# Start-up waits for the near-trace weights moved on the tensor and scalar engines, with unused step names dropped

A Trainium2 kernel in raw Bass, reviewed for correctness before it was run.

## The reference

~~~python
import numpy as np
import jax
import jax.numpy as jnp
def _softmax(x, axis=-1):
    return jax.nn.softmax(x, axis=axis)
def _gelu(x):
    return jax.nn.gelu(x, approximate=True)
def _silu(x):
    return jax.nn.silu(x)
def _sigmoid(x):
    return jax.nn.sigmoid(x)
def _layernorm(x, axis=-1, eps=1e-05):
    m = jnp.mean(x, axis=axis, keepdims=True)
    v = jnp.var(x, axis=axis, keepdims=True)
    return (x - m) / jnp.sqrt(v + eps)
def _scatter_add(tgt, idx, src, axis=0):
    return tgt.at[idx].add(src)
def _segment_sum(src, seg, n):
    return jax.ops.segment_sum(src, seg, n)
kernel_name = 'mk_cond_resid_d2_seqx_r4_dddb3f'
def setup_inputs(seed: int=0):
    np.random.seed(seed)
    _w = jnp.asarray
    def _rec_inputs():
        import jax
        import jax.numpy as jnp
        _rk = jax.random.key(seed)
        x = 7.22e-05 + 1 * jax.random.normal(jax.random.fold_in(_rk, 1), (16, 256, 256), jnp.float32)
        _lenS = 256 - jax.random.randint(jax.random.fold_in(_rk, 7), (16,), 0, max(1, 256 // 4) + 1, jnp.int32)
        _lenS2 = 256 - jax.random.randint(jax.random.fold_in(_rk, 8), (16,), 0, max(1, 256 // 4) + 1, jnp.int32)
        fside_BxSxS_0 = 4.13588e-05 + 0.999923 * jax.random.normal(jax.random.fold_in(_rk, 11), (16, 256, 256), jnp.float32)
        itok_B_18_1004 = jax.random.randint(jax.random.fold_in(_rk, 12), (16,), 18, 1005, jnp.int32)
        condB_tauraws = -5.74692 + 0.777674 * jax.random.normal(jax.random.fold_in(_rk, 13), (16,), jnp.float32)
        cond_256 = -0.000235209 + 0.019331 * jax.random.normal(jax.random.fold_in(_rk, 14), (16, 64), jnp.float32)
        condB_bn2 = jnp.zeros((16,), jnp.float32)
        cond_1024 = -4.10585e-05 + 0.0199478 * jax.random.normal(jax.random.fold_in(_rk, 16), (16, 256), jnp.float32)
        return (x, fside_BxSxS_0, itok_B_18_1004, condB_tauraws, cond_256, condB_bn2, cond_1024)
    x, fside_BxSxS_0, itok_B_18_1004, condB_tauraws, cond_256, condB_bn2, cond_1024 = _rec_inputs()
    def _L0_cond_setup():
        import jax, jax.numpy as jnp
        import numpy as np
        B, L1, L2, DIN, DOUT, H = (8, 256, 256, 256, 256, 16)
        DH = DOUT // H
        SCALE = 1.0 / np.sqrt(DH).astype(np.float32)
        key = jax.random.key(seed)
        ks = jax.random.split(key, 13)
        s = 0.02
        return {'seq1': jax.random.normal(ks[0], (B, L1, DIN), jnp.float32), 'seq2': jax.random.normal(ks[1], (B, L2, DIN), jnp.float32), 'seq_len1': jax.random.randint(ks[2], (B,), 1, L1 + 1, jnp.int32), 'Wq': jax.random.normal(ks[3], (DIN, DOUT), jnp.float32) * s, 'bq': jnp.zeros((DOUT,), jnp.float32), 'Wk': jax.random.normal(ks[4], (DIN, DOUT), jnp.float32) * s, 'bk': jnp.zeros((DOUT,), jnp.float32), 'Wv': jax.random.normal(ks[5], (DIN, DOUT), jnp.float32) * s, 'bv': jnp.zeros((DOUT,), jnp.float32), 'Wo': jax.random.normal(ks[6], (DOUT, DOUT), jnp.float32) * s, 'bo': jnp.zeros((DOUT,), jnp.float32), 'b_prev': jax.random.normal(ks[7], (1, 1, DIN), jnp.float32) * s, 'b_self': jax.random.normal(ks[8], (1, 1, DIN), jnp.float32) * s}
    _L0_cond_all = _L0_cond_setup()
    _L0_cond_in = {k: v for k, v in _L0_cond_all.items() if k in ('Wq', 'bq', 'Wk', 'bk', 'Wv', 'bv', 'Wo', 'bo', 'b_prev', 'b_self')}
    del _L0_cond_all
    def _L1_cond_setup():
        import jax, jax.numpy as jnp
        import numpy as np
        import math
        B, T, E, D = (4, 512, 256, 4)
        def _tau_init(t):
            a = 0.1 ** (1.0 / max(t - 1, 1))
            tt = -math.log(max(a, 1e-10))
            return math.log(math.exp(tt) - 1 + 1e-10)
        def causal_ema(b, tau_raw):
            alpha = jnp.exp(-jax.nn.softplus(tau_raw)).astype(b.dtype)
            def step(h, bt):
                h = alpha * h + bt
                return (h, h)
            h0 = jnp.zeros((b.shape[0], b.shape[2]), b.dtype)
            _, hs = jax.lax.scan(step, h0, jnp.swapaxes(b, 0, 1))
            return jnp.swapaxes(hs, 0, 1)
        key = jax.random.key(seed)
        ks = jax.random.split(key, 10)
        s = 0.02
        return {'x': jax.random.normal(ks[0], (B, T, E), jnp.float32), 'tau_ctx': jnp.float32(_tau_init(max(T // 2, 4))), 'tau_raws': jnp.array([_tau_init(max(T // 2 ** i, 2)) for i in range(D)], jnp.float32), 'Wg': jax.random.normal(ks[1], (E, 2 * E), jnp.float32) * s, 'bg': jnp.full((E,), -0.5, jnp.float32), 'Wn1': jax.random.normal(ks[2], (E // 4, E), jnp.float32) * s, 'bn1': jnp.zeros((E // 4,), jnp.float32), 'Wn2': jax.random.normal(ks[3], (D, E // 4), jnp.float32) * s, 'bn2': jnp.zeros((D,), jnp.float32), 'blend': jax.random.normal(ks[4], (D, E), jnp.float32) * s, 'Wsoma': jax.random.normal(ks[5], (E, E), jnp.float32) * s, 'bsoma': jnp.zeros((E,), jnp.float32), 'Wtemp': jax.random.normal(ks[6], (E, E), jnp.float32) * s, 'btemp': jnp.zeros((E,), jnp.float32), 'Wout': jax.random.normal(ks[7], (E, E), jnp.float32) * s, 'gamma': jnp.ones((E,), jnp.float32), 'beta': jnp.zeros((E,), jnp.float32)}
    _L1_cond_all = _L1_cond_setup()
    _L1_cond_in = {k: v for k, v in _L1_cond_all.items() if k in ('tau_ctx', 'Wg', 'bg', 'Wn1', 'bn1', 'Wsoma', 'bsoma', 'Wtemp', 'btemp', 'Wout', 'gamma', 'beta')}
    del _L1_cond_all
    return {'x': x, 'fside_BxSxS_0': fside_BxSxS_0, 'itok_B_18_1004': itok_B_18_1004, 'condB_tauraws': condB_tauraws, 'cond_256': cond_256, 'condB_bn2': condB_bn2, 'cond_1024': cond_1024, 'L0_cond_Wq': _L0_cond_in['Wq'], 'L0_cond_bq': _L0_cond_in['bq'], 'L0_cond_Wk': _L0_cond_in['Wk'], 'L0_cond_bk': _L0_cond_in['bk'], 'L0_cond_Wv': _L0_cond_in['Wv'], 'L0_cond_bv': _L0_cond_in['bv'], 'L0_cond_Wo': _L0_cond_in['Wo'], 'L0_cond_bo': _L0_cond_in['bo'], 'L0_cond_b_prev': _L0_cond_in['b_prev'], 'L0_cond_b_self': _L0_cond_in['b_self'], 'L1_cond_tau_ctx': _L1_cond_in['tau_ctx'], 'L1_cond_Wg': _L1_cond_in['Wg'], 'L1_cond_bg': _L1_cond_in['bg'], 'L1_cond_Wn1': _L1_cond_in['Wn1'], 'L1_cond_bn1': _L1_cond_in['bn1'], 'L1_cond_Wsoma': _L1_cond_in['Wsoma'], 'L1_cond_bsoma': _L1_cond_in['bsoma'], 'L1_cond_Wtemp': _L1_cond_in['Wtemp'], 'L1_cond_btemp': _L1_cond_in['btemp'], 'L1_cond_Wout': _L1_cond_in['Wout'], 'L1_cond_gamma': _L1_cond_in['gamma'], 'L1_cond_beta': _L1_cond_in['beta']}
def reference(x, fside_BxSxS_0, itok_B_18_1004, condB_tauraws, cond_256, condB_bn2, cond_1024, L0_cond_Wq, L0_cond_bq, L0_cond_Wk, L0_cond_bk, L0_cond_Wv, L0_cond_bv, L0_cond_Wo, L0_cond_bo, L0_cond_b_prev, L0_cond_b_self, L1_cond_tau_ctx, L1_cond_Wg, L1_cond_bg, L1_cond_Wn1, L1_cond_bn1, L1_cond_Wsoma, L1_cond_bsoma, L1_cond_Wtemp, L1_cond_btemp, L1_cond_Wout, L1_cond_gamma, L1_cond_beta):
    import jax
    import jax.numpy as jnp
    def _L0_cond_ref(seq1, seq2, seq_len1, Wq, bq, Wk, bk, Wv, bv, Wo, bo, b_prev, b_self):
        import jax, jax.numpy as jnp
        import numpy as np
        B, L1, L2, DIN, DOUT, H = (8, 256, 256, 256, 256, 16)
        DH = DOUT // H
        SCALE = 1.0 / np.sqrt(DH).astype(np.float32)
        b, l1, _ = seq1.shape
        l2 = seq2.shape[1]
        query = seq2 + b_self
        key = jnp.concatenate([seq1 + b_prev, seq2 + b_self], 1)
        value = jnp.concatenate([seq1, seq2], 1)
        q = (query @ Wq + bq).reshape(b, l2, H, DH).transpose(0, 2, 1, 3)
        k = (key @ Wk + bk).reshape(b, l1 + l2, H, DH).transpose(0, 2, 1, 3)
        v = (value @ Wv + bv).reshape(b, l1 + l2, H, DH).transpose(0, 2, 1, 3)
        score_prev = jnp.einsum('bhqd,bhkd->bhqk', q, k[:, :, :l1]) * SCALE
        score_self = (q * k[:, :, l1:]).sum(-1, keepdims=True) * SCALE
        mask = jnp.arange(l1)[None, :] < seq_len1[:, None]
        score_prev = jnp.where(mask[:, None, None, :], score_prev, -jnp.inf)
        score = jnp.concatenate([score_prev, score_self], -1)
        weights = jax.nn.softmax(score, axis=-1)
        attn = jnp.einsum('bhqk,bhkd->bhqd', weights[..., :-1], v[:, :, :l1])
        attn = attn + weights[..., -1:] * v[:, :, l1:]
        attn = attn.transpose(0, 2, 1, 3).reshape(b, l2, H * DH)
        return attn @ Wo + bo
    def _L1_cond_ref(x, tau_ctx, tau_raws, Wg, bg, Wn1, bn1, Wn2, bn2, blend, Wsoma, bsoma, Wtemp, btemp, Wout, gamma, beta):
        import jax, jax.numpy as jnp
        import numpy as np
        import math
        B, T, E, D = (4, 512, 256, 4)
        def _tau_init(t):
            a = 0.1 ** (1.0 / max(t - 1, 1))
            tt = -math.log(max(a, 1e-10))
            return math.log(math.exp(tt) - 1 + 1e-10)
        def causal_ema(b, tau_raw):
            alpha = jnp.exp(-jax.nn.softplus(tau_raw)).astype(b.dtype)
            def step(h, bt):
                h = alpha * h + bt
                return (h, h)
            h0 = jnp.zeros((b.shape[0], b.shape[2]), b.dtype)
            _, hs = jax.lax.scan(step, h0, jnp.swapaxes(b, 0, 1))
            return jnp.swapaxes(hs, 0, 1)
        ctx = causal_ema(x, tau_ctx)
        gate_in = jnp.concatenate([x, ctx], axis=-1)
        wg = jax.nn.sigmoid(jnp.einsum('btc,ec->bte', gate_in, Wg) + bg)
        gated = x * wg
        h1 = jax.nn.gelu(jnp.einsum('btc,hc->bth', x, Wn1) + bn1, approximate=False)
        mod = 0.5 + jax.nn.sigmoid(jnp.einsum('bth,dh->btd', h1, Wn2) + bn2)
        traces = jax.vmap(lambda tau, m: causal_ema(gated * m[..., None], tau))(tau_raws, jnp.moveaxis(mod, -1, 0))
        blend_w = jax.nn.softmax(blend, axis=0)
        temporal = jnp.einsum('dbtc,dc->btc', traces, blend_w)
        gate = jax.nn.sigmoid(jnp.einsum('btc,ec->bte', temporal, Wtemp) + btemp)
        soma = jax.nn.gelu(jnp.einsum('btc,ec->bte', x, Wsoma) + bsoma, approximate=False)
        out = jnp.einsum('btc,ec->bte', soma * gate, Wout)
        mu = out.mean(-1, keepdims=True)
        var = out.var(-1, keepdims=True)
        return (out - mu) / jnp.sqrt(var + 1e-05) * gamma + beta
    x = x + _L0_cond_ref(x, fside_BxSxS_0, itok_B_18_1004, L0_cond_Wq, L0_cond_bq, L0_cond_Wk, L0_cond_bk, L0_cond_Wv, L0_cond_bv, L0_cond_Wo, L0_cond_bo, L0_cond_b_prev, L0_cond_b_self)
    x = x + _L1_cond_ref(x, L1_cond_tau_ctx, condB_tauraws, L1_cond_Wg, L1_cond_bg, L1_cond_Wn1, L1_cond_bn1, cond_256, condB_bn2, cond_1024, L1_cond_Wsoma, L1_cond_bsoma, L1_cond_Wtemp, L1_cond_btemp, L1_cond_Wout, L1_cond_gamma, L1_cond_beta)
    return x
_drawn_inputs = setup_inputs
def setup_inputs(seed=0):
    import zlib
    import numpy as np
    out = dict(_drawn_inputs(seed))
    spreads = {'condB_bn2': (0.0, 2.0),
     'L0_cond_bq': (0.0, 0.8),
     'L0_cond_bk': (0.0, 2.0),
     'L0_cond_bv': (0.0, 0.1),
     'L0_cond_bo': (0.0, 0.1),
     'L1_cond_bg': (-0.5, 0.6),
     'L1_cond_bn1': (0.0, 2.0),
     'L1_cond_bsoma': (0.0, 0.1),
     'L1_cond_btemp': (0.0, 0.33),
     'L1_cond_gamma': (1.0, 0.2),
     'L1_cond_beta': (0.0, 0.1)}
    factors = {'fside_BxSxS_0': 8.0,
     'condB_tauraws': 8.0,
     'cond_256': 8.0,
     'cond_1024': 64.0,
     'L0_cond_Wq': 8.0,
     'L0_cond_Wk': 8.0,
     'L0_cond_b_prev': 8.0,
     'L0_cond_b_self': 8.0,
     'L1_cond_Wn1': 8.0}
    for name, (base, spread) in spreads.items():
        noise = np.random.default_rng([zlib.crc32(name.encode()), seed]).standard_normal(out[name].shape)
        drawn = base * np.exp(spread * noise) if base else spread * noise
        out[name] = jnp.asarray(drawn.astype(out[name].dtype))
    for name, factor in factors.items():
        out[name] = (out[name] * factor).astype(out[name].dtype)
    return out
~~~

## The kernel before

This version passed the check below.

Parts that the change does not touch are left out, as marked.

~~~python
from contextlib import ExitStack
import numpy as np
import concourse.bass as bass
from concourse import mybir
ALU = mybir.AluOpType
ACT = mybir.ActivationFunctionType
AX = mybir.AxisListType
F32 = mybir.dt.float32
BF16 = mybir.dt.bfloat16
F32R = mybir.dt.float32r
I32 = mybir.dt.int32
P = 128
B, T, E, H = 16, 256, 256, 16
DH = E // H
NB = E // P
D = 16
HID = 64
CH = 8
NCH = T // CH
NEAR_AT = (5, 6, 8, 11, 13, 15, 16, 17)
SB = 4
SCALE = 1.0 / float(np.sqrt(DH))
EPS = 1e-5
MASKED = -1e30
TOP_BITS = -(1 << 12)
KROWS = 96
PARTS = ((0, 0), (0, 1), (1, 0), (1, 1), (0, 2), (2, 0))
FIRST, LOOP_FIRST, PAIRS, LAST = -1, 5, (B - 2 - 5) // 2, B + 2
STEPS = 32
M_AT = 1
A_AT = 22
A_NOW = STEPS - A_AT
class Step:
# ... lines 34 to 45 left out
    def before(self, c):
        return self.k is None and self.c < c
    def is_number(self, c):
        return self.k is None and self.c == c
def iterations(eng, body, before):
    for c in range(FIRST, LOOP_FIRST):
        if c in before:
            before[c]()
        body(Step(None, c))
    with eng.Fori(0, PAIRS) as k:
        body(Step(k, LOOP_FIRST))
        body(Step(k, LOOP_FIRST + 1))
    for c in range(LOOP_FIRST + 2 * PAIRS, LAST + 1):
        body(Step(None, c))
class Signal:
    def __init__(self, sem, per=1):
# ... lines 62 to 72 left out
class Banks:
# ... lines 74 to 78 left out
    def wait_free(self, eng, name, i):
# ... lines 80 to 82 left out
        while True:
# ... lines 84 to 89 left out
            if (i + lag).valid():
                return wait(eng, signal, i + lag, nth)
DVE_WQ, DVE_BIAS, DVE_WK, DVE_MASK, DVE_SP1, DVE_SP2, DVE_EXP, DVE_BLEND, DVE_DECAY, DVE_DONE = (
    3, 7, 10, 15, 16, 17, 22, 27, 34, 37)
ACT_DONE, POOL_DONE, POOL_NEAR = 7, 12, 44
def build(nc, d, out):
    ctx = ExitStack()
    with ctx:
        def sb(name, shape, dt=F32):
            return ctx.enter_context(nc.sbuf_tensor(name, shape, dt))
        def two(name, shape, dt=F32):
            return [sb(f"{name}{p}", shape, dt) for p in range(2)]
        def psum(name, shape):
            return ctx.enter_context(nc.psum_tensor(name, shape, F32))
        def sem(name):
            return ctx.enter_context(nc.semaphore(name))
# ... lines 106 to 138 left out
        mask_dram = nc.dram_tensor("mask_scratch", (B, T), BF16, kind="Internal").ap()
# ... lines 140 to 197 left out
        loaded_1st, loaded_2nd, loaded_3rd, loaded_4th = (sem("loaded_" + n) for n in ("1st", "2nd", "3rd", "4th"))
        set_dve, set_act, set_pe, set_pool = (sem(n) for n in ("set_dve", "set_act", "set_pe", "set_pool"))
        mask_stored = sem("mask_stored")
        pe_passed, dve_passed, pool_passed, sp_passed = (sem(n + "_passed") for n in ("pe", "dve", "pool", "sp"))
# ... lines 202 to 207 left out
        NQ, NK, NM, NX = 16 * len(PARTS), 16 * (len(PARTS) + 1), 16 * 3, 16 * 2
# ... lines 209 to 269 left out
        def _(sp_eng):
# ... lines 271 to 287 left out
            load_x(Step(None, 1))
            sp_eng.wait_ge(set_dve, DVE_MASK)
            sp_eng.dma_start(mask_dram, mask_rows[:, :]).then_inc(mask_stored, 16)
            def body(i):
                b = i + 1
                if b.valid() and not i.before(1):
# ... lines 294 to 321 left out
                b = i
                if b.valid():
                    wait(sp_eng, top_t_ready, b)
                    for n in range(3):
                        sp_eng.dma_start(q_stack[b.par][KROWS + 1 + n:KROWS + 2 + n, :, :],
                                         top_t[16 * n:16 * n + 16, :]).then_inc(max_stacked[b.par], 16)
            iterations(sp_eng, body, {0: load_rest})
            for p in range(2):
                sp_eng.wait_ge(stored[p], 16 * (B // 2))
        @block.tensor
        def _(pe):
            mm, tr = nc.tensor.matmul, nc.tensor.transpose
            def product(dst, lhs, rhs, kbs, start=True):
                for k in kbs:
                    last = mm(dst, lhs(k), rhs(k), start=(k == kbs[0]), stop=(k == kbs[-1]))
                return last
            def blk(n):
                return slice(P * n, P * n + P)
            pe.wait_ge(loaded_1st, LOADED_1ST)
            for n, (w, c) in enumerate(((wq, "b_self"), (wk, "b_prev"), (wk, "b_self"))):
                for e in range(NB):
                    last = product(o_psum[0][:, 2 * n + e:2 * n + e + 1], lambda k: w[:, k, blk(e)],
                                   lambda k: col(c, k), (0, 1))
            last.then_inc(set_pe, 1)
            pe.wait_ge(set_dve, DVE_WQ)
            def blend_by_trace():
                pe.wait_ge(set_dve, DVE_BLEND)
                for e in range(NB):
                    last = tr(o_psum[1][:, blk(e)], blend_8[:, e, :, :].rearrange("p r d -> p (r d)"), ident[:, :])
                last.then_inc(set_pe, 1)
            def stacks_ready():
                pe.wait_ge(set_pool, POOL_DONE)
                pe.wait_ge(loaded_3rd, LOADED_3RD)
            def decays_ready():
                pe.wait_ge(set_dve, DVE_DECAY + 1)
                pe.wait_ge(loaded_4th, LOADED_4TH)
            def near_weights_ready():
                pe.wait_ge(set_dve, DVE_DONE)
                pe.wait_ge(set_pool, POOL_NEAR)
                pe.wait_ge(set_act, ACT_DONE)
            def projected(name, done, b, weights, rows, i):
                side.wait_free(pe, name, i)
                ps = side.bank(name)
                for e in range(NB):
                    last = product(ps[:, 256 * e:256 * e + 256], lambda k: weights[:, k, blk(e)],
                                   rows, range(NB))
                last.then_inc(done.sem, 1)
            def product3(dst, lhs, rhs, cols):
                (lt, lr), (rt, rr) = lhs, rhs
                for k in range(NB):
                    for n, (a, b) in enumerate(((lt, rr), (lr, rt), (lt, rt))):
                        last = mm(dst, cols(a, k), b[:, k, :], start=(k == 0 and n == 0), stop=(k == NB - 1 and n == 2))
                return last
            def split_product(name, done, lhs, rhs, i):
                side.wait_free(pe, name, i)
                for n in range(NB):
                    last = product3(side.bank(name)[:, 256 * n:256 * n + 256], lhs, rhs, lambda a, k: a[:, k, blk(n)])
                last.then_inc(done.sem, 1)
            def natural(name, done, rows, weights, i):
                side.wait_free(pe, name, i)
                ps = side.bank(name)
                for t in range(NB):
                    last = product(ps[:, 256 * t:256 * t + 256], lambda k: rows[:, k, blk(t)],
                                   lambda k: weights[:, k, :], (0, 1))
                last.then_inc(done.sem, 1)
            def flipped(name, done, src, i):
                side.wait_free(pe, name, i)
                ps = side.bank(name)
                for a in range(NB):
                    for c in range(NB):
                        last = tr(ps[:, 256 * a + P * c:256 * a + P * c + P], src[:, c, blk(a)], ident[:, :])
                last.then_inc(done.sem, 1)
            def slot(h):
                return h % 8 * NB + h // 8
            def max_scores(b, h, i):
                if h == 0:
                    wait_dma(pe, q_stacked, b, NQ)
                    wait_dma(pe, k_stacked, b, NK)
                score.wait_free(pe, f"m{h}", i)
                ps = score.bank(f"m{h}")
                for t in range(NB):
                    last = mm(ps[:, 256 * t:256 * t + 256], q_stack[b.par][0:KROWS + 1, slot(h), blk(t)],
                              k_stack[b.par][0:KROWS + 1, slot(h), :], start=True, stop=True)
                last.then_inc(pe_max.sem, 1)
            def attend_scores(b, h, i):
                if h == 0:
                    wait_dma(pe, max_stacked, b, NM)
                score.wait_free(pe, f"a{h}", i)
                ps = score.bank(f"a{h}")
                for k in range(NB):
                    last = mm(ps[:, 256 * k:256 * k + 256], k_stack[b.par][0:KROWS + 4, slot(h), blk(k)],
                              q_stack[b.par][0:KROWS + 4, slot(h), :], start=True, stop=True)
                last.then_inc(pe_score.sem, 1)
            def attend_values(b, g):
                wait(pe, probs_ready, b, 4 * g + 4)
                if g == 0:
                    wait(pe, v_ready, b)
                if g % 2 == 0:
                    wait(pe, o_ready, b + -1, g // 2 + 1)
                for k in range(NB):
                    for j in range(4):
                        h = 4 * g + j
                        last = mm(o_psum[g // 2][32 * j:32 * j + 32, 256 * (g % 2):256 * (g % 2) + 256],
                                  v_ones[b.par][:, k, h, :], probs[:, h % 8, k, :], start=(k == 0), stop=(k == NB - 1))
                last.then_inc(pe_av.sem, 1)
            def near(b, n, i):
                if n == 0:
                    wait(pe, mod_chain, b)
                side.wait_free(pe, f"near{n}", i)
                w = NCH * (CH - n)
                rhs = mod_stack[:, :].rearrange("p (j r) -> p j r", r=CH)[:, :, 0:CH - n]
                for c in range(NB):
                    last = mm(side.bank(f"near{n}")[:, w * c:w * c + w], near_w[:, n, blk(c)], rhs, start=True, stop=True)
                last.then_inc(pe_near.sem, 1)
            def body(i):
                bp, bm, bt, bx, bz = i + 1, i, i + -1, i + -2, i + -3
                for u in range(STEPS):
                    if u < H - A_NOW and bt.valid():
                        attend_scores(bt, A_NOW + u, i)
                    if M_AT <= u < M_AT + H and bm.valid():
                        max_scores(bm, u - M_AT, i)
                    if u >= A_AT and bm.valid():
                        attend_scores(bm, u - A_AT, i)
                    if u in (0, 1) and bx.valid():
                        if u == 0:
                            wait(pe, ctx_ready, bx)
                            side.wait_free(pe, "wg", i)
                        last = product(side.bank("wg")[:, 256 * u:256 * u + 256], lambda k: wg[:, k, blk(u)],
                                       lambda k: x1t[bx.par][:, k, :] if k < NB else ctx_t[:, k - NB, :],
                                       range(2 * NB))
                        if u == 1:
                            last.then_inc(pe_wg.sem, 1)
                    if u == 2 and bp.valid():
                        wait(pe, x2_split, bp)
                        split_product("q", pe_q, wq_parts, x2_parts, i)
                    if u == 3 and bt.valid():
                        attend_values(bt, 2)
                    if u == 4 and bp.valid():
                        wait(pe, x_split, bp)
                        if i.first():
                            pe.wait_ge(set_dve, DVE_WK)
                        split_product("k", pe_k, wk_parts, x_parts, i)
                    if u == 4 and bx.valid():
                        wait(pe, gated_ready, bx)
                        flipped("gn", pe_gn, gated, i)
                    if u == 7 and bt.valid():
                        attend_values(bt, 3)
                    if u == 9 and bt.valid():
                        wait(pe, o_ready, bt)
                        for t in range(NB):
                            side.wait_free(pe, f"on{t}", i)
                            for g in range(4):
# ... lines 474 to 503 left out
                    if u == 15 and bp.valid():
                        if i.first():
                            pe.wait_ge(loaded_2nd, LOADED_2ND)
                            pe.wait_ge(set_dve, DVE_MASK)
                        split_product("vs", pe_vs, x2_parts, wv_parts, i)
                    if u == 16 and bt.valid():
# ... lines 510 to 523 left out
                    if u == 19 and bm.valid():
                        wait(pe, top_chain, bm)
                        side.wait_free(pe, "nm", i)
                        passed_by(pe, pe_passed)
                        for t in range(NB):
                            last = tr(side.bank("nm")[0:3 * H, P // 2 * t:P // 2 * t + P // 2].bitcast(BF16),
                                      top_part[:, t, :, :].rearrange("p n h -> p (n h)"), ident_b[:, :])
                        last.then_inc(pe_nm.sem, 1)
                    if u == 20 and bx.valid():
                        projected("soma", pe_soma, bx, wsoma, lambda k: x1t[bx.par][:, k, :], i)
                    if u == 21 and bx.valid():
                        wait(pe, temporal_ready, bx)
                        projected("gate", pe_gate, bx, wtemp, lambda k: temporal[:, k, :], i)
                    if u == 21 and bp.valid():
                        split_product("ks", pe_ks, wk_parts, x2_parts, i)
                    if u == 21 and i.is_number(0):
                        blend_by_trace()
                    if u == 23 and bx.valid():
                        flipped("x1n", pe_x1n, x1t[bx.par], i)
                    if u == 24 and bt.valid():
                        wait(pe, mod_ready, bt)
                        side.wait_free(pe, "modn", i)
                        passed_by(pe, pe_passed)
                        for t in range(NB):
                            last = tr(side.bank("modn")[:, D * t:D * t + D], mod[0:D, blk(t)], ident[0:D, 0:D])
                        last.then_inc(pe_modn.sem, 1)
                    if u == 25 and bp.valid():
                        wait(pe, self_prod_ready, bp)
                        flipped("prn", pe_prn, self_prod, i)
                    if u == 27 and bm.valid():
                        attend_values(bm, 0)
                    if u == 28 and bx.valid():
                        wait(pe, mixed_ready, bx)
                        natural("out", pe_out, mixed, wout, i)
                    if u == 31 and bm.valid():
                        attend_values(bm, 1)
            iterations(pe, body, {0: stacks_ready, 1: decays_ready, 2: near_weights_ready})
        def halves(bank):
            return bank[:, :].rearrange("p (n t) -> p n t", n=NB)
        def over_blocks(row):
            return row[:, :].unsqueeze(1).to_broadcast([P, NB, E])
        @block.scalar
        def _(act):
            fn = nc.scalar.activation
            done = [0]
            def mark(ins):
                done[0] += 1
                ins.then_inc(set_act, 1)
            def decays():
                act.wait_ge(set_dve, DVE_SP1)
                mark(fn(sp_u[:, :], sp_t[:, :], ACT.Exp))
                act.wait_ge(set_dve, DVE_SP2)
                mark(fn(sp_t[:, :], sp_u[:, :], ACT.Ln))
                act.wait_ge(set_dve, DVE_EXP)
                mark(fn(sp_u[:, 0:1], sp[:, D + 1:D + 2], ACT.Exp, scale=-1.0))
                mark(fn(pow_col[:, :], c_dist, ACT.Exp, scale=neg_sp[:, 0:1]))
                mark(fn(far_out[:, :, :], c_out_e, ACT.Exp, scale=neg_sp[:, 0:1]))
                mark(fn(far_in[:, :, :], far_in[:, :, :], ACT.Exp, scale=-1.0))
                mark(fn(blend_t[:, :, :], blend_t[:, :, :], ACT.Exp))
                assert done[0] == ACT_DONE
            def near_weights_made():
                act.wait_ge(set_pool, POOL_NEAR)
            act.wait_ge(set_dve, DVE_BIAS)
            def attend(b, h):
                wait(act, pe_score, b, h + 1)
                if h >= 8:
                    wait(act, pe_av, b, (h - 8) // 4 + 1)
                else:
                    wait(act, pe_av, b + -1, h // 4 + 3)
                fn(probs[:, h % 8, :, :], halves(score.bank(f"a{h}")), ACT.Exp).then_inc(probs_ready.sem, 1)
            def body(i):
                bp, bm, bt, bx, bz = i + 1, i, i + -1, i + -2, i + -3
                for u in range(STEPS):
                    if u < H - A_NOW and bt.valid():
                        attend(bt, A_NOW + u)
                    if u >= A_AT and bm.valid():
                        attend(bm, u - A_AT)
                    if u == 2 and bx.valid():
                        wait(act, pe_wg, bx)
                        for e in range(NB):
                            last = fn(gate_g[:, e, :], halves(side.bank("wg"))[:, e, :], ACT.Tanh,
                                      bias=half_b[:, e:e + 1], scale=0.5)
                        last.then_inc(gate_g_ready.sem, 1)
                    if u == 3 and bp.valid():
                        wait(act, pe_q, bp)
                        wait_dma(act, q_stacked, bp + -1, NQ)
                        for e in range(NB):
                            last = fn(qf[:, e, :], halves(side.bank("q"))[:, e, :], ACT.Identity,
                                      bias=bias_q[:, e:e + 1], scale=SCALE)
                        last.then_inc(q_ready.sem, 1)
                        wait(act, q_ready, bp)
                        fn(q_part[0][:, :, :], qf[:, :, :], ACT.Copy).then_inc(q_high.sem, 1)
                    if u == 5 and bp.valid():
                        wait(act, pe_k, bp)
                        wait_dma(act, k_stacked, bp + -1, NK)
                        for e in range(NB):
                            last = fn(kf[:, e, :], halves(side.bank("k"))[:, e, :], ACT.Identity,
                                      bias=bias_kp[:, e:e + 1])
                        last.then_inc(k_ready.sem, 1)
                        wait(act, k_ready, bp)
                        fn(k_part[0][:, :, :], kf[:, :, :], ACT.Copy).then_inc(k_high.sem, 1)
                    if u == 5 and bx.valid():
                        wait(act, pe_gn, bx)
                        fn(gated_n[:, :, :], halves(side.bank("gn")), ACT.Copy).then_inc(gated_n_ready.sem, 1)
                    if u == 5 and bp.valid():
                        wait(act, q_res_ready, bp)
                        fn(q_part[1][:, :, :], q_res[:, :, :], ACT.Copy).then_inc(q_mid.sem, 1)
                    if u == 17 and bt.valid():
                        wait(act, pe_h1, bt)
                        fn(hid[0:HID, :], side.bank("h1")[0:HID, 0:T], ACT.Gelu,
                           bias=col("bn1")[0:HID, :]).then_inc(hid_ready.sem, 1)
                    if u in (1, 8) and bt.valid():
                        n = u // 8
                        wait(act, pe_av, bt, 2 * n + 2)
                        if n == 0:
                            wait(act, pe_on, bt + -1)
                        fn(o_t[:, 2 * n:2 * n + 2, :], halves(o_psum[n]), ACT.Copy).then_inc(o_ready.sem, 1)
                    if u == 21 and bx.valid():
                        wait(act, pe_soma, bx)
                        wait(act, mixed_ready, bx + -1)
                        for e in range(NB):
                            last = fn(soma[:, e, :], halves(side.bank("soma"))[:, e, :], ACT.Gelu,
                                      bias=col("bsoma", e))
                        last.then_inc(soma_ready.sem, 1)
                    if u == 19 and bt.valid():
                        wait(act, pe_mod, bt)
                        fn(mod_th[:, :], side.bank("mod")[:, 0:T], ACT.Tanh, bias=half_b[:, 4:5],
                           scale=0.5).then_inc(mod_th_ready.sem, 1)
                    if u == 10 and bp.valid():
                        wait(act, k_res_ready, bp)
                        fn(k_part[1][:, :, :], k_res[:, :, :], ACT.Copy).then_inc(k_mid.sem, 1)
                    if u == 12 and bt.valid():
                        wait(act, pe_at, bt)
                        fn(attn_t[:, :, :], halves(side.bank("at")), ACT.Copy).then_inc(attn_t_ready.sem, 1)
                    if u == 13 and bx.valid():
                        wait(act, pe_y, bx)
                        fn(far_n[:, :, :], halves(side.bank("y")), ACT.Copy).then_inc(far_n_ready.sem, 1)
                    if u == 20 and bm.valid():
                        wait(act, pe_nm, bm)
                        wait_dma(act, max_stacked, bm + -1, NM)
                        fn(top_t[:, :], side.bank("nm")[0:3 * H, 0:P].bitcast(BF16), ACT.Copy)\
                            .then_inc(top_t_ready.sem, 1)
                    if u == 21 and bm.valid():
                        wait(act, top_chain, bm, 3)
                        fn(self_p[:, :, :], self_diff[:, :, :], ACT.Exp).then_inc(self_p_ready.sem, 1)
                    if u == 22 and bx.valid():
                        wait(act, pe_gate, bx)
                        for e in range(NB):
                            last = fn(gate_t[:, e, :], halves(side.bank("gate"))[:, e, :], ACT.Tanh,
                                      bias=half_b[:, 2 + e:3 + e], scale=0.5)
                        last.then_inc(gate_t_ready.sem, 1)
            iterations(act, body, {0: decays, 2: near_weights_made})
        @block.vector
        def _(dve):
            v = nc.vector
            done = [0]
            def step(ins):
                done[0] += 1
                ins.then_inc(set_dve, 1)
                dve.wait_ge(set_dve, done[0])
            def at(mark):
                assert done[0] == mark, (done[0], mark)
            def split_weights(parts, whole):
                step(v.tensor_scalar(top_bits[:, :, :].bitcast(I32), whole[:, :, :].bitcast(I32), TOP_BITS, None,
                                     ALU.bitwise_and))
                step(v.tensor_copy(parts[0][:, :, :], top_bits[:, :, :]))
                step(v.tensor_tensor(parts[1][:, :, :], whole[:, :, :], top_bits[:, :, :], ALU.subtract))
            def split_x(parts, whole, done_, b):
                v.tensor_scalar(top_bits[:, :, :].bitcast(I32), whole[:, :, :].bitcast(I32), TOP_BITS, None,
                                ALU.bitwise_and).then_inc(done_.sem, 1)
                wait(dve, done_, b, 1)
                v.tensor_copy(parts[0][:, :, :], top_bits[:, :, :]).then_inc(done_.sem, 1)
                v.tensor_tensor(parts[1][:, :, :], whole[:, :, :], top_bits[:, :, :],
                                ALU.subtract).then_inc(done_.sem, 1)
                wait(dve, done_, b)
            dve.wait_ge(loaded_1st, LOADED_1ST)
            split_weights(wq_parts, wq)
            at(DVE_WQ)
            wait_dma(dve, x_in, Step(None, 0), NX)
            split_x(x2_parts, x2t, x2_split, Step(None, 0))
            dve.wait_ge(set_pe, 1)
            step(v.tensor_tensor(bias_q[:, :], o_psum[0][:, 0:2], cols[:, 0:2], ALU.add))
            step(v.tensor_scalar(bias_q[:, :], bias_q[:, :], SCALE, None, ALU.mult))
            step(v.tensor_tensor(bias_kp[:, :], o_psum[0][:, 2:4], cols[:, 2:4], ALU.add))
            step(v.tensor_tensor(bias_ks[:, :], o_psum[0][:, 4:6], cols[:, 2:4], ALU.add))
            at(DVE_BIAS)
            split_weights(wk_parts, wk)
            at(DVE_WK)
# ... lines 712 to 716 left out
            at(DVE_MASK)
            dve.wait_ge(set_pool, POOL_DONE)
            def decays():
                dve.wait_ge(loaded_3rd, LOADED_3RD)
                step(v.scalar_tensor_tensor(sp_t[:, :], taus[:, :], -1.0, taus[:, :], ALU.mult, ALU.min))
                at(DVE_SP1)
                dve.wait_ge(set_act, 1)
                step(v.tensor_scalar(sp_u[:, :], sp_u[:, :], 1.0, None, ALU.add))
                at(DVE_SP2)
                dve.wait_ge(set_act, 2)
                step(v.scalar_tensor_tensor(sp[:, :], taus[:, :], 0.0, sp_t[:, :], ALU.max, ALU.add))
                step(v.tensor_scalar(neg_sp[:, :], sp[:, D:D + 1], -1.0, None, ALU.mult))
# ... lines 729 to 734 left out
            def blend_softmax():
                dve.wait_ge(set_act, ACT_DONE)
                step(v.reduce_sum(blend_s[:, :], blend_t[:, :, :], AX.X))
                step(v.reciprocal(blend_s[:, :], blend_s[:, :]))
# ... lines 739 to 751 left out
            def blend_made():
# ... lines 753 to 756 left out
                step(v.tensor_scalar(wout[:, :, :], wout[:, :, :], 0.5, None, ALU.mult))
                at(DVE_DONE)
            def add_bias_v(dst, name, done_, b):
                v.tensor_tensor(dst, halves(side.bank(name)).rearrange("p n (h d) -> p n h d", d=DH),
                                over_blocks(bv_row).rearrange("p n (h d) -> p n h d", d=DH),
                                ALU.add).then_inc(done_.sem, 1)
            def near(b, n):
# ... lines 764 to 771 left out
                v.tensor_tensor(near_p[n % 2][:, :, 0:CH - n],
                                gated[:, :, :].rearrange("p c (j r) -> p (c j) r", r=CH)[:, :, 0:CH - n],
                                side.bank(f"near{n}")[:, 0:w].rearrange("p (j r) -> p j r", r=CH - n),
                                ALU.mult).then_inc(near_prod.sem, 1)
            def body(i):
                bn, bp, bm, bt, bx, bz = i + 2, i + 1, i, i + -1, i + -2, i + -3
                for u in range(STEPS):
                    if u == 19 and i.is_number(0):
                        blend_softmax()
                    if M_AT <= u < M_AT + H and bm.valid():
# ... lines 782 to 816 left out
                    if u == 29 and bx.valid():
# ... lines 818 to 827 left out
                        for t in range(NB):
                            v.scalar_tensor_tensor(centred[:, t, :], halves(side.bank("out"))[:, t, :],
                                                   mean_var[:, t, 0:1], gamma_row[:, :], ALU.subtract,
                                                   ALU.mult).then_inc(norm_chain.sem, 1)
                    if u == 0 and bz.valid():
                        wait(dve, rstd_ready, bz)
                        wait(dve, norm_chain, bz)
                        wait(dve, x1_beta_ready, bz)
                        wait_dma(dve, stored, bz + -2, 16)
                        for t in range(NB):
                            last = v.scalar_tensor_tensor(result[bz.par][:, t, :], centred[:, t, :], rstd[:, t:t + 1],
                                                          x1_beta[:, t, :], ALU.mult, ALU.add)
                        last.then_inc(result_ready.sem, 1)
# ... lines 841 to 884 left out
                    if u == 19 and bx.valid():
                        wait(dve, pe_yt, bx)
                        wait(dve, near_added, bx)
                        v.tensor_tensor(temporal[:, :, :], near_sum[:, :, :], halves(side.bank("yt")),
                                        ALU.add).then_inc(temporal_ready.sem, 1)
                    if u == 23 and i.is_number(0):
                        blend_made()
                    if u in (27, 28) and bn.valid():
# ... lines 893 to 907 left out
                    if u == 26 and bp.valid():
                        wait(dve, pe_prn, bp)
                        v.reduce_sum(self_score[bp.par][:, :, :].rearrange("p t (e h) -> p (t e) h", e=NB),
                                     side.bank("prn")[:, :].rearrange("p (x d h) -> p x h d", d=DH, h=8),
                                     AX.X).then_inc(self_score_ready.sem, 1)
            iterations(dve, body, {0: decays})
        @block.gpsimd
        def _(pool):
            g = nc.gpsimd
            done = [0]
            def step(ins):
                done[0] += 1
                ins.then_inc(set_pool, 1)
                pool.wait_ge(set_pool, done[0])
            step(g.memset(wn2[HID:P, :], 0.0))
            step(g.memset(hid[HID:P, :], 0.0))
            step(g.memset(minus_half[:, :], -0.5))
            for p in range(2):
                step(g.memset(v_ones[p][:, :, :, :], 0.0))
                step(g.memset(q_stack[p][KROWS:P, :, :], 1.0))
                step(g.memset(k_stack[p][KROWS:P, :, :], -1.0))
            for p in range(2):
                step(g.memset(v_ones[p][:, :, :, DH:DH + 1], 1.0))
            step(g.memset(mod_res[:, :], 0.0))
            assert done[0] == POOL_DONE
            def near_weights(pairs):
                pool.wait_ge(set_dve, DVE_DONE)
                for pair in pairs:
                    for n in range(2):
                        step(g.tensor_scalar(near_f[:, n, :], blend[:, :], pow_col[:, 2 * pair + n:2 * pair + n + 1],
                                             0.0, ALU.mult, ALU.add))
                    step(g.tensor_scalar(near_h[:, :, :], near_f[:, :, :], 1.0, 0.0, ALU.mult, ALU.add))
                    step(g.tensor_scalar(near_r[:, :, :], near_h[:, :, :], c_slot[:, 1:2], 0.0, ALU.mult, ALU.add))
                    step(g.tensor_tensor(near_r[:, :, :], near_r[:, :, :], near_f[:, :, :], ALU.add))
                    step(g.tensor_scalar(near_m[:, :, :], near_r[:, :, :], 1.0, 0.0, ALU.mult, ALU.add))
                    step(g.tensor_scalar(near_f[:, :, :], near_m[:, :, :], c_slot[:, 2:3], 0.0, ALU.mult, ALU.add))
                    step(g.tensor_tensor(near_w[:, 2 * pair:2 * pair + 2, :], near_f[:, :, :], near_r[:, :, :],
                                         ALU.add))
                if CH // 2 - 1 in pairs:
                    assert done[0] == POOL_NEAR
            def residual(dst, whole, part, done_, b):
                g.tensor_tensor(dst[:, :, :], whole[:, :, :], part[:, :, :], ALU.subtract).then_inc(done_.sem, 1)
            def near_add(b, n):
                wait(pool, near_prod, b, n + 1)
                if n > 1:
                    wait(pool, near_added, b, n - 1)
                rows = near_sum[:, :, :].rearrange("p c (j r) -> p (c j) r", r=CH)[:, :, n:CH]
                g.tensor_tensor(rows, rows, near_p[n % 2][:, :, 0:CH - n], ALU.add).then_inc(near_added.sem, 1)
            def body(i):
                bp, bm, bt, bx, bz = i + 1, i, i + -1, i + -2, i + -3
                for u in range(STEPS):
                    if u == 28 and i.is_number(0):
                        near_weights((0, 1))
                    if u in (11, 28) and i.is_number(1):
                        near_weights((2 + (u == 28),))
                    if u == 4 and bp.valid():
                        wait(pool, q_high, bp)
                        residual(q_res, qf, q_part[0], q_res_ready, bp)
                    if u == 7 and bp.valid():
                        wait(pool, k_high, bp)
                        residual(k_res, kf, k_part[0], k_res_ready, bp)
                    if u == 6 and bp.valid():
                        wait(pool, q_mid, bp)
                        wait(pool, q_res_ready, bp)
                        residual(q_part[2], q_res, q_part[1], q_low, bp)
                    if u == 10 and bt.valid():
                        wait(pool, num_chain, bt)
                        heads = num[:, :, :].rearrange("p t (h d) -> p (t h) d", d=DH)
                        g.tensor_tensor(attn[:, :, :].rearrange("p t (h d) -> p (t h) d", d=DH), heads,
                                        rden[:, :, :].rearrange("p t h -> p (t h)").unsqueeze(2)
                                        .to_broadcast([P, NB * H, DH]), ALU.mult).then_inc(attn_ready.sem, 1)
                    if u == 11 and bp.valid():
                        wait(pool, k_mid, bp)
                        wait(pool, k_res_ready, bp)
                        residual(k_part[2], k_res, k_part[1], k_low, bp)
                    if u == 26 and bt.valid():
                        wait(pool, mod_n_ready, bt)
                        for k, (lo, hi) in enumerate(((0, 4 * CH), (4 * CH, 6 * CH))):
                            last = g.tensor_tensor(state_in[:, lo:hi, :], far_in[:, lo:hi, :],
                                                   mod_n[:, k, :].unsqueeze(1).to_broadcast([P, hi - lo, D]), ALU.mult)
                        last.then_inc(state_in_ready.sem, 1)
                    if u in NEAR_AT[1:] and bx.valid():
                        near_add(bx, NEAR_AT.index(u))
                    if u == 20 and bt.valid():
                        wait(pool, mod_th_ready, bt)
                        passed_by(pool, pool_passed)
# ... lines 994 to 1020 left out
                    if u == 29 and bx.valid():
                        wait(pool, norm_chain, bx, 5)
                        g.tensor_tensor(rstd[:, :], var_eps[:, :], minus_half[:, :], ALU.pow)\
                            .then_inc(rstd_ready.sem, 1)
            iterations(pool, body, {})
def constants():
    far_e, far_m = np.zeros((P, 6, CH, 1), np.float32), np.zeros((P, 6, CH, 1), np.float32)
# ... lines 1028 to 1044 left out
def kernel(**inputs):
# ... lines 1046 to 1061 left out
    cols[:, 17] = np.tile(a["condB_bn2"], P // D)
    tau = a["condB_tauraws"]
    cols[:, 18:] = np.concatenate([np.broadcast_to(tau, (P, D)), np.tile(tau, P // D)[:, None],
# ... lines 1065 to 1068 left out
    feeds = {
# ... lines 1070 to 1072 left out
        "wn1": blocks(a["L1_cond_Wn1"].T), "wn2": np.ascontiguousarray(np.tile(a["cond_256"].T, (1, P // D))),
# ... lines 1074 to 1082 left out
    d = {k: nc.dram_tensor(f"in_{k}", v.shape, mybir.dt.from_np(v.dtype), kind="ExternalInput").ap()
         for k, v in feeds.items()}
    d["mask"] = lambda rows, b: rows[b].unsqueeze(0).unsqueeze(1).to_broadcast([1, H, T])
    out = nc.dram_tensor("out", (B, P, NB, E), F32, kind="ExternalOutput").ap()
# ... lines 1087 to 1091 left out
~~~

## The change

The kernel prepares the near-trace weights on the pool engine during iterations 0 and 1. Until now the tensor and scalar engines stopped before iteration 2 until that work was done. The change puts each wait at the first operation of iteration 2 that needs it: the first `near` product on the tensor engine and the first `gate_g` activation on the scalar engine. Independent attention work of iteration 2 can then overlap the tail of the weight preparation. The explicit wait for the scalar engine's set-up and three unused `bz` names are removed.

~~~diff
--- before.py
+++ after.py
@@ -354,12 +354,8 @@
                 pe.wait_ge(loaded_3rd, LOADED_3RD)
             def decays_ready():
                 pe.wait_ge(set_dve, DVE_DECAY + 1)
                 pe.wait_ge(loaded_4th, LOADED_4TH)
-            def near_weights_ready():
-                pe.wait_ge(set_dve, DVE_DONE)
-                pe.wait_ge(set_pool, POOL_NEAR)
-                pe.wait_ge(set_act, ACT_DONE)
             def projected(name, done, b, weights, rows, i):
                 side.wait_free(pe, name, i)
                 ps = side.bank(name)
                 for e in range(NB):
@@ -426,16 +422,19 @@
                 last.then_inc(pe_av.sem, 1)
             def near(b, n, i):
                 if n == 0:
                     wait(pe, mod_chain, b)
+                    if i.is_number(2):
+                        pe.wait_ge(set_dve, DVE_DONE)
+                        pe.wait_ge(set_pool, POOL_NEAR)
                 side.wait_free(pe, f"near{n}", i)
                 w = NCH * (CH - n)
                 rhs = mod_stack[:, :].rearrange("p (j r) -> p j r", r=CH)[:, :, 0:CH - n]
                 for c in range(NB):
                     last = mm(side.bank(f"near{n}")[:, w * c:w * c + w], near_w[:, n, blk(c)], rhs, start=True, stop=True)
                 last.then_inc(pe_near.sem, 1)
             def body(i):
-                bp, bm, bt, bx, bz = i + 1, i, i + -1, i + -2, i + -3
+                bp, bm, bt, bx = i + 1, i, i + -1, i + -2
                 for u in range(STEPS):
                     if u < H - A_NOW and bt.valid():
                         attend_scores(bt, A_NOW + u, i)
                     if M_AT <= u < M_AT + H and bm.valid():
@@ -556,9 +555,9 @@
                         wait(pe, mixed_ready, bx)
                         natural("out", pe_out, mixed, wout, i)
                     if u == 31 and bm.valid():
                         attend_values(bm, 1)
-            iterations(pe, body, {0: stacks_ready, 1: decays_ready, 2: near_weights_ready})
+            iterations(pe, body, {0: stacks_ready, 1: decays_ready})
         def halves(bank):
             return bank[:, :].rearrange("p (n t) -> p n t", n=NB)
         def over_blocks(row):
             return row[:, :].unsqueeze(1).to_broadcast([P, NB, E])
@@ -580,10 +579,8 @@
                 mark(fn(far_out[:, :, :], c_out_e, ACT.Exp, scale=neg_sp[:, 0:1]))
                 mark(fn(far_in[:, :, :], far_in[:, :, :], ACT.Exp, scale=-1.0))
                 mark(fn(blend_t[:, :, :], blend_t[:, :, :], ACT.Exp))
                 assert done[0] == ACT_DONE
-            def near_weights_made():
-                act.wait_ge(set_pool, POOL_NEAR)
             act.wait_ge(set_dve, DVE_BIAS)
             def attend(b, h):
                 wait(act, pe_score, b, h + 1)
                 if h >= 8:
@@ -591,16 +588,18 @@
                 else:
                     wait(act, pe_av, b + -1, h // 4 + 3)
                 fn(probs[:, h % 8, :, :], halves(score.bank(f"a{h}")), ACT.Exp).then_inc(probs_ready.sem, 1)
             def body(i):
-                bp, bm, bt, bx, bz = i + 1, i, i + -1, i + -2, i + -3
+                bp, bm, bt, bx = i + 1, i, i + -1, i + -2
                 for u in range(STEPS):
                     if u < H - A_NOW and bt.valid():
                         attend(bt, A_NOW + u)
                     if u >= A_AT and bm.valid():
                         attend(bm, u - A_AT)
                     if u == 2 and bx.valid():
                         wait(act, pe_wg, bx)
+                        if i.is_number(2):
+                            act.wait_ge(set_pool, POOL_NEAR)
                         for e in range(NB):
                             last = fn(gate_g[:, e, :], halves(side.bank("wg"))[:, e, :], ACT.Tanh,
                                       bias=half_b[:, e:e + 1], scale=0.5)
                         last.then_inc(gate_g_ready.sem, 1)
@@ -671,9 +670,9 @@
                         for e in range(NB):
                             last = fn(gate_t[:, e, :], halves(side.bank("gate"))[:, e, :], ACT.Tanh,
                                       bias=half_b[:, 2 + e:3 + e], scale=0.5)
                         last.then_inc(gate_t_ready.sem, 1)
-            iterations(act, body, {0: decays, 2: near_weights_made})
+            iterations(act, body, {0: decays})
         @block.vector
         def _(dve):
             v = nc.vector
             done = [0]
@@ -953,9 +952,9 @@
                     wait(pool, near_added, b, n - 1)
                 rows = near_sum[:, :, :].rearrange("p c (j r) -> p (c j) r", r=CH)[:, :, n:CH]
                 g.tensor_tensor(rows, rows, near_p[n % 2][:, :, 0:CH - n], ALU.add).then_inc(near_added.sem, 1)
             def body(i):
-                bp, bm, bt, bx, bz = i + 1, i, i + -1, i + -2, i + -3
+                bp, bm, bt, bx = i + 1, i, i + -1, i + -2
                 for u in range(STEPS):
                     if u == 28 and i.is_number(0):
                         near_weights((0, 1))
                     if u in (11, 28) and i.is_number(1):
~~~

## The check

The check is the build for the chip, then a run in the instruction-level simulator with its race detector on. The run must end, and the outputs must be finite and agree with the reference within bounds. The ways it can end:

A. it passes
B. a data race: two accesses to the same memory (SBUF, PSUM or DRAM) that nothing orders, a PSUM bank conflict among them
C. a semaphore race: a wait that different increments can meet, or an increment or clear that is not ordered with a wait and can change what the wait sees
D. deadlock or hang: instructions wait on each other for ever, whether the build finds the cycle, the simulator stops, or the run times out
E. NaN or inf turns up in an output or on the way
F. wrong values: finite, but they differ from the reference by more than the check allows
G. a read of memory that was never written or still holds another tile's data, or an access out of bounds
H. the build refuses the kernel: no space, an operand or instruction that the hardware rules do not allow, or a check of the builder such as low-precision accumulation
I. the chip stops the program with an error

## The review, before the run

**Counts.** Pool set-up makes 3 + 2·3 + 2 + 1 = 12 steps, which is `POOL_DONE`. Each pair in `near_weights` makes 2 + 6 = 8 steps. The calls are `(0, 1)` in iteration 0, then `(2,)` and `(3,)` in iteration 1, so the total is 12 + 32 = 44 = `POOL_NEAR`. Only Pool's steps raise `set_pool`, and 44 is its last value. `DVE_DONE` = 37 is likewise final. No different increment can meet either moved wait.

**`near_w`: Pool writes, PE reads.** The only PE read shown is the `mm` in `near`. The old barrier stood before iteration 2, so the first legal call was already `near(bx=0, 0, i=2)`. The new waits sit under `n == 0` and `i.is_number(2)`, before any matmul. Later `n` and later iterations follow in PE order. Iteration 2 is peeled (`LOOP_FIRST` is 5), so `is_number(2)` is true exactly once.

**Dropped `set_act >= ACT_DONE`.** `blend_softmax` opens with `dve.wait_ge(set_act, ACT_DONE)`. PE's `decays_ready` at iteration 1 waits for `DVE_DECAY + 1` = 35, which DVE reaches only after that. ACT's set-up results are therefore ordered before PE in iteration 1.

**DVE set-up results used before `near`.** The `wg` products at u = 0 and 1 of iteration 2 now precede the explicit `DVE_DONE` wait. `blend_made` runs at u = 23 of iteration 0. DVE then prepares batch `bn` = 2 at u = 27 and 28. PE waits `x2_split` for `bp` = 2 at u = 2 of iteration 1, so step 37 is already behind it. `wout`, scaled in that last step, is read at u = 28, after both routes.

**`o_psum[1]`.** `blend_by_trace` fills it in iteration 0 and `blend_made` reads it. `attend_values(bt, 2)` overwrites it at u = 3 of iteration 1. The wait for 35 in `decays_ready` is unchanged.

**ACT and Pool scratch.** This place deserves the least trust. ACT never reads `near_w`, so its wait most likely protects storage shared with `near_f`, `near_h`, `near_r` or `near_m`; the allocations are not shown.
- Before the new wait, iteration 2 of ACT writes only `probs` (`attend`) and `o_t` (u = 1). Both are also written in iteration 1 while Pool is using the scratch. Sharing there would already have raced.
- ACT's buffers first written in iteration 2 are `gate_g` (u = 2), `gated_n` (5), `far_n` (13), `soma` (21) and `gate_t` (22). All come at or after the wait.
- DVE's visible new writers follow too: `gated` should wait on `gate_g_ready`, and the near products wait on PE. A hidden DVE write on `bx` before `gated` that shares scratch would be exposed; none is visible.

**PSUM reuse.** PE can now enter iteration 2 earlier. Score and side banks are still guarded by `wait_free`, and `o_psum` by `wait(pe, o_ready, b + -1, ...)`. Iterations 3 onward never had the barrier and rely on the same waits.

**Deadlock.** Pool's pair 3 at u = 28 of iteration 1 follows only iteration-1 work. PE and ACT have issued that work before reaching the new waits. Both waits are later than before, and no new edge points backward.

**Names.** `bz` is gone from PE, ACT and Pool. The ACT body is fully shown and does not use it. PE and Pool have omitted stretches, but their visible tasks end at `bx`, including `rstd` at u = 29. The consumer on `bz` is DVE, whose tuple keeps the name. A hidden use would stop the build.

**Numerics, shapes, memory.** No operand, dtype, access pattern or allocation changes, so values differ only if an ordering is lost.

Chances: A 89%, B 5%, C 1%, D 1%, E 0.5%, F 1%, G 0.5%, H 1.5%, I 0.5%.

Forecast: A

## The result

The version passed the check.

## Which parts matter

Each of these was run through the same check:

- the change without its part at lines 358 to 361 (from `def near_weights_ready():`) of the kernel before: passed the check
- the change without its part at lines 430 to 437 (from `side.wait_free(pe, f"near{n}", i)`) of the kernel before: passed the check
- the change without its part at lines 584 to 595 (from `def near_weights_made():`) of the kernel before: passed the check

## Why

**`near_w`, written by Pool and read by PE.** In the changed kernel, `near` holds both waits under `n == 0` and `i.is_number(2)`, ahead of its first `mm`. For i = 2, `bx = i + -2` is 0, the first batch. `LOOP_FIRST` is 5, so iteration 2 is unrolled and `is_number(2)` can be true there.

The value 44 comes out exactly. Set-up makes 12 Pool steps. Each pair in `near_weights` makes 8, and four pairs make 32. The builder's `assert done[0] == POOL_NEAR` holds the count. No printed step raises `set_pool` to 45.

**That wait is not the only order.** One run left out the part at lines 430 to 437. The barrier before iteration 2 was still gone, so PE had neither the old wait nor the new one. It passed with the race detector on, so something else orders the reads.

The printed code offers one route. At u == 2 of iteration 2, ACT executes `act.wait_ge(set_pool, POOL_NEAR)` before the activations that raise `gate_g_ready`. PE executes `wait(pe, gated_ready, bx)` at u == 4. If `gated` is made from `gate_g`, and `near` is called after that wait, `near_w` is complete by then. DVE's making of `gated` and PE's call of `near` are not printed, so this route is inferred.

**`DVE_DONE`.** `near_weights` begins with `pool.wait_ge(set_dve, DVE_DONE)`, so any instruction ordered after `POOL_NEAR` is also ordered after DVE step 37. That step scales `wout`, which PE reads at u == 28.

**The dropped `ACT_DONE` wait.** DVE's `blend_softmax` starts with `dve.wait_ge(set_act, ACT_DONE)`. PE's `decays_ready`, before iteration 1, still waits for `DVE_DECAY + 1` = 35, a count DVE reaches only later. The removed wait was already implied.

**ACT's move.** Before its new wait, ACT in iteration 2 writes `probs` and, at u == 1, `o_t`. Both were already written in iteration 1 while Pool was still making weights. `gate_g`, the first ACT buffer new to iteration 2, is written after the wait. If it shares storage with Pool's scratch, putting the wait after the activations could open a race. The allocations are not printed, and this was not run.

**Progress.** Pool's last pair is at u == 28 of iteration 1. In that iteration `bx` is -1, so Pool has no `near_add` to wait on. PE and ACT issue all their iteration 1 work before the moved waits.

Had the last pair stood at u == 28 of iteration 2, Pool would first reach its task at u == 4 and wait for `q_high` of `bp` = 3. ACT raises that at u == 3, behind its own wait at u == 2 for `POOL_NEAR`, which Pool raises only at u == 28: a cycle. Not run.

**The other two runs.** Leaving out the parts at lines 358 to 361 and 584 to 595 brings back a function nobody calls and, in the second, an unused name. They emit the same waits as the changed kernel, so they say nothing about ordering.

**Not settled.** No run removed ACT's wait, or both moved waits together. What ACT's wait protects, whether it alone covers PE, and whether the move saves time remain open.

## On a chip

Nothing shown ran on a chip, so the moved waits are tested only in the simulator. The hand-off itself rests on Pool instructions that raise `set_pool`; the Trainium skill's GPSIMD Engine Reference says such an instruction completes only when all eight cores are done, with written data landed in SBUF. Any gain in time from the earlier start is likewise unmeasured.

## The review in hindsight

The forecast of A was right. Two steps support it: the count of 44 against the place of the waits before the first `mm` in `near`, and the check that Pool's last pair needs no work of iteration 2.

The review did not look for a second order. It rightly took the moved PE waits as an order for `near_w`: "The new waits sit under `n == 0` and `i.is_number(2)`, before any matmul." The run without them also passed, so they were not the only order. The review had a link of the likely second route in hand, "`gated` should wait on `gate_g_ready`", but used it only for Pool's scratch.

For `DVE_DONE` it argued through DVE's work at u = 27 and 28, whose body is not printed. The line `pool.wait_ge(set_dve, DVE_DONE)` gives a shorter proof for everything after `POOL_NEAR`, `wout` included. It does not by itself cover the `wg` products at u = 0 and 1, for which the review made its argument.

The place it trusted least, storage shared between ACT's buffers and Pool's scratch, was not tested: no run dropped ACT's wait.

## What to carry to other kernels

When a start-up barrier is split into later waits, list every buffer the engine touches between the old place and the new one, and find an order for each. A wait may already be implied by another engine's: here PE passed without its own wait while ACT's remained. Before calling a wait necessary or redundant, follow the chain through the other engines, because removing the wait at the other end as well is a different case and needs its own run.
